# A change to a kernel

A Trainium2 kernel in raw Bass. Each change is traced through the code before it is run; then its result is given, and at the end why.

## The inputs

From the reference program:

~~~python
kernel_name = 'mk_adj_preln_d2_adj_512_28f7ba'
~~~

The reference program's inputs, by name, type and shape:

~~~text
x: float32 [128, 128, 512]
adj: float32 [128, 128]
L0_gnn_b: float32 [128]
L1_gnn_Wq: float32 [512, 512]
L1_gnn_bq: float32 [512]
L1_gnn_Wk: float32 [512, 512]
L1_gnn_bk: float32 [512]
L1_gnn_Wv: float32 [512, 512]
L1_gnn_bv: float32 [512]
~~~

## The kernel

This version passes the check below. Parts that the changes do not touch are left out, as marked.

~~~python
from contextlib import ExitStack
import numpy as np
import concourse.bass as bass
from concourse import mybir
ALU = mybir.AluOpType
ACT = mybir.ActivationFunctionType
F32 = mybir.dt.float32
F16 = mybir.dt.float16
U32 = mybir.dt.uint32
AX = mybir.AxisListType
P = 128
H, HD = 8, 64
GROUP = 4
RING = 8
H_SCALE = 2.0 ** 11
W_SCALE = 2.0 ** 14
P_SCALE = 2.0 ** -21
BIAS_SHARE = 2.0 ** -8
EXP_BITS = 0x7F800000
LOAD_AHEAD, MOMENTS_AHEAD, NORM_AHEAD, PREP_AHEAD, X1_AHEAD = 8, 6, 5, 4, 1
ATTN_BEHIND, OUT_BEHIND = 5, 6
def graph_layers(nc, x, adj, b0, wq, bq, wk, bk, wv, bv, out):
    B, N, D = x.shape
    assert N == P and D == H * HD and B % (2 * GROUP) == 0
    KC = D // P
    VW = HD + 1
    VP = HD + 2
    with ExitStack() as ctx:
# ... lines 29 to 32 left out
        def sem(name):
            return ctx.enter_context(nc.semaphore(name))
        ident = sb("ident", [P, P])
        ones = sb("ones", [P, P])
        adj_sb = sb("adj_sb", [P, P])
        mask8 = sb("mask8", [P, P])
        adjT = sb("adjT", [P, 2, P], F16)
        w_raw = sb("w_raw", [P, 3, KC, D])
        w16 = sb("w16", [P, 3, 2, KC, D], F16)
        bqk = sb("bqk", [P, 2, KC])
        b0_col = sb("b0_col", [P, 1])
        bv_rows = sb("bv_rows", [P, D])
        peak = sb("peak", [P, 4])
        peak_all = sb("peak_all", [P, 4])
        peak_min = sb("peak_min", [P, 4])
        pow2 = sb("pow2", [P, 4])
        pow2_inv = sb("pow2_inv", [P, 4])
        pow2_inv15 = sb("pow2_inv15", [P, 4])
        pow2_invx = sb("pow2_invx", [P, 4])
        up = sb("up", [P, 4])
        down = sb("down", [P, 4])
        undo = sb("undo", [P, 3])
        redo = sb("redo", [P, 2])
        score_scale = sb("score_scale", [P, 1])
        bqk_peak = sb("bqk_peak", [P, 2])
        w_peak = sb("w_peak", [P, 2])
        bqk_up = sb("bqk_up", [P, 2, KC])
# ... lines 60 to 65 left out
        y = sb("y", [P, 2, D])
        stats = sb("stats", [P, 2, 6])
        mean_var = sb("mean_var", [P, 2, 2])
        var_eps = sb("var_eps", [P, 2, 1])
        inv_std = sb("inv_std", [P, 2, 1])
        h_mul = sb("h_mul", [P, 2, 2])
        h_add = sb("h_add", [P, 2, 1])
        h32 = sb("h32", [P, 2, D])
        h16 = sb("h16", [P, 4, 2, D], F16)
        hT = sb("hT", [P, 2, 2, KC, GROUP, P], F16)
        a_max = sb("a_max", [P, RING, 1])
        c_col = sb("c_col", [P, RING, 1])
        qk32 = sb("qk32", [P, 2, GROUP * P])
        qkT = sb("qkT", [P, 2, 2, 2, KC, GROUP, P], F16)
        v16 = sb("v16", [P, 2, 2, GROUP, H, VP], F16)
        masked = sb("masked", [P, H, P])
        row_max = sb("row_max", [P, H])
        shifted = sb("shifted", [P, H, P])
        probs = sb("probs", [P, H, P])
        probsT = sb("probsT", [P, 2, H, P], F16)
        inv_sum = sb("inv_sum", [P, 2, H // 2])
        out_scale = sb("out_scale", [P, 2, H // 2])
        attn = sb("attn", [P, 2, D])
        proj = ps("proj", [P, 4, 512])
        A_BANK, V_BANK = 2, 3
        sc = ps("sc", [P, 2, 512])
        o_ps = ps("o_ps", [P, 2, 512])
# ... lines 93 to 101 stand in the diff
        hT_done = [sem(f"hT_done{i}") for i in range(GROUP)]
        a_ready, a_evac = sem("a_ready"), sem("a_evac")
        qk_ready, qk_evac, qk_head_done, qk_rest_done = sem("qk_ready"), sem("qk_evac"), sem("qk_head_done"), sem("qk_rest_done")
        v_ready, v_head_done, v_evac = sem("v_ready"), sem("v_head_done"), sem("v_evac")
        s_ready, masked_done, max_done, shifted_done, probs_done = (
            sem("s_ready"), sem("masked_done"), sem("max_done"), sem("shifted_done"), sem("probs_done"))
        pt_ready, pt_head_done, pt_evac = sem("pt_ready"), sem("pt_head_done"), sem("pt_evac")
        o_ready, inv_sum_done, out_scale_done, o_evac = sem("o_ready"), sem("inv_sum_done"), sem("out_scale_done"), sem("o_evac")
        c_done, xc_done, x1_done, y_done = sem("c_done"), sem("xc_done"), sem("x1_done"), sem("y_done")
        def wait(eng, s, count):
            if not isinstance(count, int) or count > 0:
                eng.wait_ge(s, count)
        def in_range(base, k):
# ... lines 115 to 127 stand in the diff
            for k in range(RING):
                slot(B - RING, k)
        block = ctx.enter_context(nc.Block())
        @block.sync
        def _(sp):
            def load(base, k):
                if in_range(base, k):
                    wait(sp, x1_done, base + k - RING + 1)
                    sp.dma_start(x_in[:, k % RING, :], x[base + k, :, :]).then_inc(x_loaded[k % RING], 16)
            def store(base, k):
                if in_range(base, k):
                    sp.wait_ge(y_done, base + k + 1)
# ... lines 140 to 153 stand in the diff
                    sp.dma_start_transpose(
                        hT[:, k // GROUP % 2, :, :, k % GROUP, :].rearrange("p s c n -> p (s c) n"),
                        h16[:, k % 4, :, :].rearrange("p s n -> p (s n)")).then_inc(hT_done[k % GROUP], 16)
            def slot(base, k):
                store(base, k - OUT_BEHIND)
                if isinstance(base, int) and in_range(base, k + PREP_AHEAD):
                    sp.wait_ge(h_rest_done, base + k + PREP_AHEAD + 1)
                    wait(sp, v_ready, base + k - k % GROUP)
                transpose(base, k + PREP_AHEAD)
                load(base, k + LOAD_AHEAD)
            for k in range(PREP_AHEAD):
                sp.wait_ge(h_rest_done, k + 1)
                transpose(0, k)
            slots(sp, slot)
            for k in range(-OUT_BEHIND, 0):
                store(B, k)
            for k in range(2):
                sp.wait_ge(y_stored[k], 16 * (B // 2))
        @block.gpsimd
        def _(pool):
            pool.memset(ident[:, :], 0.0).then_inc(ident_step, 1)
            pool.memset(minus_half[:, :], -0.5).then_inc(pool_const, 1)
            pool.memset(eps[:, :], 1e-5).then_inc(pool_const, 1)
            pool.memset(plus_minus[:, 0:1], H_SCALE).then_inc(pool_const, 1)
            pool.memset(plus_minus[:, 1:2], -H_SCALE).then_inc(pool_const, 1)
            pool.wait_ge(ident_step, 1)
            pool.affine_select(out=ident[:, :], in_=ident[:, :], compare_op=ALU.not_equal, fill=1.0, base=0,
                               pattern=[[-1, P]], channel_multiplier=1).then_inc(ident_step, 1)
            pool.wait_ge(pool_const, 4)
            def norm_scales(base, k):
                if in_range(base, k):
                    r = k % 2
                    m = base + k
                    pool.wait_ge(mv_done, m + 1)
                    pool.tensor_tensor(var_eps[:, r, :], mean_var[:, r, 1:2], eps[:, :], ALU.add).then_inc(norm_step, 1)
                    pool.wait_ge(norm_step, 3 * m + 1)
                    pool.tensor_tensor(inv_std[:, r, :], var_eps[:, r, :], minus_half[:, :],
                                       ALU.pow).then_inc(norm_step, 1)
                    pool.wait_ge(norm_step, 3 * m + 2)
                    wait(pool, h_head_done, m - 1)
                    wait(pool, h32_done, m - 1)
                    pool.tensor_tensor(h_mul[:, r, :], inv_std[:, r, :].to_broadcast([P, 2]), plus_minus[:, :],
                                       ALU.mult).then_inc(norm_step, 1)
                    pool.wait_ge(norm_step, 3 * m + 3)
                    pool.tensor_tensor(h_add[:, r, :], mean_var[:, r, 0:1], h_mul[:, r, 1:2],
                                       ALU.mult).then_inc(norm_done, 1)
            def rest(base, k):
                if in_range(base, k):
                    pool.wait_ge(h32_done, base + k + 1)
                    pool.wait_ge(h_head_done, base + k + 1)
                    if in_range(base, k - 4):
                        pool.wait_ge(a_ready, base + k - 3)
                        wait_transposed(pool, base, k - 4)
                    pool.tensor_tensor(h16[:, k % 4, 1, :], h32[:, k % 2, :], h16[:, k % 4, 0, :],
                                       ALU.subtract).then_inc(h_rest_done, 1)
            def finish(base, k):
                if in_range(base, k):
                    m = base + k
                    pool.wait_ge(o_evac, m + 1)
                    pool.wait_ge(x1_done, m + 1)
                    wait(pool, y_stored[k % 2], (m - k % 2) * 8)
                    pool.tensor_tensor(y[:, k % 2, :], attn[:, k % 2, :], x1[:, k % RING, :],
                                       ALU.add).then_inc(y_done, 1)
            def add_c(base, k):
                if in_range(base, k):
                    m = base + k
                    wait(pool, y_done, m - RING + 1)
                    wait(pool, x1_done, m)
                    pool.tensor_tensor(xbv[:, :], x_in[:, k % RING, :], bv_rows[:, :], ALU.add).then_inc(xc_done, 1)
                    pool.wait_ge(xc_done, m + 1)
                    pool.wait_ge(c_done, m + 1)
                    pool.tensor_tensor(x1[:, k % RING, :], xbv[:, :],
                                       c_col[:, k % RING, :].to_broadcast([P, D]), ALU.add).then_inc(x1_done, 1)
            def qk_rest(base, k, u):
                if in_range(base, k):
                    count = 2 * (base + k) + u % 2 + 1
                    pool.wait_ge(qk_evac, count)
# ... lines 231 to 247 stand in the diff
                rest(base, k + NORM_AHEAD)
                qk_rest(base, k, u)
# ... lines 250 to 256 stand in the diff
        def _(act):
            def normalise(base, k):
                if in_range(base, k):
                    m = base + k
                    act.wait_ge(norm_done, m + 1)
                    wait(act, h_rest_done, m - 1)
                    if in_range(base, k - 4):
                        act.wait_ge(a_ready, m - 3)
                        wait_transposed(act, base, k - 4)
                    args = dict(scale=h_mul[:, k % 2, 0:1], bias=h_add[:, k % 2, :])
                    nc.scalar.activation(h32[:, k % 2, :], x_in[:, k % RING, :], ACT.Relu, **args).then_inc(h32_done, 1)
                    nc.scalar.activation(h16[:, k % 4, 0, :], x_in[:, k % RING, :], ACT.Relu, **args).then_inc(h_head_done, 1)
# ... lines 269 to 274 stand in the diff
                    nc.scalar.activation(qk_place(k, u, 0), place, ACT.Identity, scale=P_SCALE, bias=bias).then_inc(qk_head_done, 1)
                    wait(act, qk_rest_done, count - 2)
                    nc.scalar.activation(qk32[:, u % 2, :], place, ACT.Identity, scale=P_SCALE, bias=bias).then_inc(qk_evac, 1)
            def v_head(base, k):
                if in_range(base, k):
                    act.wait_ge(v_ready, base + k + 1)
                    nc.scalar.activation(v16[:, 0, k // GROUP % 2, k % GROUP, :, 0:HD],
                                         proj[:, V_BANK, :].rearrange("p (h d) -> p h d", d=HD),
                                         ACT.Copy, scale=P_SCALE).then_inc(v_head_done, 1)
            def exps(base, k):
                if in_range(base, k):
                    m = base + k
                    act.wait_ge(shifted_done, m + 1)
                    wait(act, pt_ready, m)
                    nc.scalar.activation(probs[:, :, :], shifted[:, :, :], ACT.Exp, scale=HD ** -0.5).then_inc(probs_done, 1)
            def probs_head(base, k, banks=sc):
                if in_range(base, k):
                    m = base + k
# ... lines 293 to 316 stand in the diff
                u = 2 * (k % GROUP)
                v_head(base, k - 1)
                c_of(base, k + X1_AHEAD)
                normalise(base, k + NORM_AHEAD)
                qk_out(base, k, u)
# ... lines 322 to 332 stand in the diff
        def _(dve):
            def stats_of(base, k):
                if in_range(base, k):
                    m = base + k
                    dve.wait_ge(x_loaded[k % RING], 16 * 1 + (m - k % RING) * 2)
                    nc.vector.bn_stats(stats[:, k % 2, :], x_in[:, k % RING, :]).then_inc(bn_done, 1)
            def moments_wait(base, k):
                if in_range(base, k):
                    dve.wait_ge(bn_done, base + k + 1)
                    wait(dve, norm_done, base + k - 1)
            def moments_of(base, k):
                if in_range(base, k):
                    nc.vector.bn_aggr(mean_var[:, k % 2, :], stats[:, k % 2, :]).then_inc(mv_done, 1)
            def adjacency_out(base, k):
                if in_range(base, k):
                    m = base + k
                    dve.wait_ge(a_ready, m + 1)
                    wait(dve, c_done, m - RING + 1)
                    nc.vector.tensor_reduce(a_max[:, k % RING, :], proj[:, A_BANK, :], AX.X, ALU.max).then_inc(a_evac, 1)
            def v_rest(base, k):
                if in_range(base, k):
                    dve.wait_ge(v_head_done, base + k + 1)
                    nc.vector.scalar_tensor_tensor(
                        v16[:, 1, k // GROUP % 2, k % GROUP, :, 0:HD],
                        proj[:, V_BANK, :].rearrange("p (h d) -> p h d", d=HD), P_SCALE,
                        v16[:, 0, k // GROUP % 2, k % GROUP, :, 0:HD], ALU.mult, ALU.subtract).then_inc(v_evac, 1)
            def probs_rest(base, k, banks=sc):
# ... lines 360 to 373 stand in the diff
                    nc.vector.tensor_reduce(row_max[:, :], masked[:, :, :], AX.X, ALU.max).then_inc(max_done, 1)
                    dve.wait_ge(max_done, m + 1)
                    wait(dve, probs_done, m)
                    nc.vector.tensor_tensor(shifted[:, :, :], masked[:, :, :],
                                            row_max[:, :].unsqueeze(2).to_broadcast([P, H, P]), ALU.subtract).then_inc(shifted_done, 1)
            def attention_out(base, k):
                if in_range(base, k):
                    m = base + k
                    dve.wait_ge(o_ready, m + 1)
                    nc.vector.reciprocal(inv_sum[:, :, :], o_view[:, :, :, HD]).then_inc(inv_sum_done, 1)
                    dve.wait_ge(inv_sum_done, m + 1)
                    nc.vector.tensor_scalar(out_scale[:, :, :], inv_sum[:, :, :], undo[:, 2:3], None,
                                            ALU.mult).then_inc(out_scale_done, 1)
                    dve.wait_ge(out_scale_done, m + 1)
                    wait(dve, y_done, m - 1)
                    nc.vector.tensor_tensor(attn[:, k % 2, :].rearrange("p (t h d) -> p t h d", t=2, d=HD),
# ... lines 390 to 454 stand in the diff
                attention_out(base, k - OUT_BEHIND)
                stats_of(base, k + MOMENTS_AHEAD)
                moments_wait(base, k + MOMENTS_AHEAD)
# ... lines 458 to 472 stand in the diff
            def adjacency(base, k):
                if in_range(base, k):
                    pe.wait_ge(h_rest_done, base + k + 1)
                    wait(pe, a_evac, base + k)
                    for i, (s, t) in enumerate(PAIRS):
                        last = nc.tensor.matmul(proj[:, A_BANK, :], adjT[:, s, :], h16[:, k % 4, t, :],
                                                start=(i == 0), stop=(i == 2))
                    last.then_inc(a_ready, 1)
            def qk_chunk(base, k, u):
                if in_range(base, k):
# ... lines 483 to 488 stand in the diff
                        for i, (s, t) in enumerate(PAIRS):
                            last = nc.tensor.matmul(proj[:, u % 2, :], w16[:, j, s, c, col * P:(col + 1) * P],
                                                    hT[:, k // GROUP % 2, t, c, :, :].rearrange("p g n -> p (g n)"),
                                                    start=(c == 0 and i == 0), stop=(c == KC - 1 and i == 2))
# ... lines 493 to 498 stand in the diff
                            last = nc.tensor.matmul(proj[:, V_BANK, :], hT[:, k // GROUP % 2, s, c, k % GROUP, :],
                                                    w16[:, 2, t, c, :], start=(c == 0 and i == 0),
                                                    stop=(c == KC - 1 and i == 2))
                    last.then_inc(v_ready, 1)
            def scores(base, k, banks=sc, in_tail=False):
                if in_range(base, k):
                    m = base + k
                    pe.wait_ge(qk_rest_done, 2 * (m - k % GROUP + GROUP))
                    if not in_tail:
                        wait(pe, pt_evac, m)
                    for c in range(KC):
                        for i, (s, t) in enumerate(PAIRS):
                            for half in range(2):
                                rows = slice(half * HD, half * HD + HD)
                                last = nc.tensor.matmul(banks[:, half, c * P:(c + 1) * P],
                                                        qkT[rows, k // GROUP % 2, s, 0, c, k % GROUP, :],
                                                        qkT[rows, k // GROUP % 2, t, 1, c, k % GROUP, :],
                                                        start=(i == 0), stop=(i == 2))
                    last.then_inc(s_ready, 1)
            def probs_transposed(base, k, banks=sc):
                if in_range(base, k):
                    pe.wait_ge(probs_done, base + k + 1)
                    for i in range(H):
                        last = nc.tensor.transpose(banks[:, i // 4, i % 4 * P:(i % 4 + 1) * P], probs[:, i, :], ident[:, :])
                    last.then_inc(pt_ready, 1)
            def probs_times_v(base, k):
                if in_range(base, k):
                    m = base + k
                    pe.wait_ge(pt_evac, m + 1)
                    pe.wait_ge(v_evac, m + 1)
                    wait(pe, o_evac, m)
                    for h in range(H):
                        for i, (s, t) in enumerate(PAIRS):
                            w = HD if t else VW
                            last = nc.tensor.matmul(o_view[:, h // 4, h % 4, 0:w], probsT[:, s, h % 2 * 4 + h // 2, :],
                                                    v16[:, t, k // GROUP % 2, k % GROUP, h, 0:w],
                                                    start=(i == 0), stop=(i == 2))
                    last.then_inc(o_ready, 1)
            pe.wait_ge(ident_step, 2)
            pe.wait_ge(adj_loaded, 16)
            nc.tensor.transpose(proj[:, A_BANK, 0:P], adj_sb[:, :], ident[:, :]).then_inc(adjT_ready, 1)
# ... lines 540 to 546 stand in the diff
                qk_chunk(base, k, u)
                qk_chunk(base, k, u + 1)
                probs_transposed(base, k - ATTN_BEHIND)
                adjacency(base, k + PREP_AHEAD)
                v_rows(base, k)
                probs_times_v(base, k - ATTN_BEHIND)
# ... lines 553 to 564 stand in the diff
    import concourse.bacc as _bacc
    from concourse.bass_utils import run_bass_kernel_spmd as _run
    nc = _bacc.Bacc("TRN2", target_bir_lowering=False, num_devices=1)
    arrays, args = {}, []
    for name in _INS:
        a = np.ascontiguousarray(inputs[name])
        arrays[f"in_{name}"] = a
        args.append(nc.dram_tensor(f"in_{name}", a.shape, mybir.dt.from_np(a.dtype), kind="ExternalInput").ap())
    out = nc.dram_tensor("out_x", inputs["x"].shape, F32, kind="ExternalOutput").ap()
    graph_layers(nc, *args, out)
    r = _run(nc, [arrays], core_ids=[0])
    return r.results[0]["out_x"]
~~~

## The check

Each version is built for the chip and then run in the instruction-level simulator with its race detector on. The run must end, and the outputs must be finite and agree with the reference within bounds. A version can fail by a data race, a semaphore race, a deadlock, NaN or inf, wrong values, a read of memory that it has not written, or a refusal by the build. The simulator fills memory that was never written with NaN and refuses most reads of bytes that still belong to an earlier tile.

## Change 1, to the kernel above

~~~diff
--- before.py
+++ after.py
@@ -93,9 +93,12 @@
         o_view = o_ps[:, :, 0:H // 2 * VW].rearrange("p t (h e) -> p t h e", e=VW)
         x_loaded = [sem(f"x_loaded{i}") for i in range(RING)]
         y_stored = [sem(f"y_stored{i}") for i in range(2)]
-        adj_loaded, w_loaded, bias_loaded = sem("adj_loaded"), sem("w_loaded"), sem("bias_loaded")
+        adj_loaded, bias_loaded = sem("adj_loaded"), sem("bias_loaded")
+        w_loaded = [sem(f"w_loaded{j}") for j in range(3)]
         ident_step, pool_const = sem("ident_step"), sem("pool_const")
         peak_done, peak_all_done, scale_step, scale_done = sem("peak_done"), sem("peak_all_done"), sem("scale_step"), sem("scale_done")
+        w_peak_done, down_done, undo_done, redo_done, bias_done, score_scale_done = (
+            sem("w_peak_done"), sem("down_done"), sem("undo_done"), sem("redo_done"), sem("bias_done"), sem("score_scale_done"))
         mask_done, adjT_ready, heads_done, rests_done = sem("mask_done"), sem("adjT_ready"), sem("heads_done"), sem("rests_done")
         bn_done, mv_done, norm_step, norm_done = sem("bn_done"), sem("mv_done"), sem("norm_step"), sem("norm_done")
         h32_done, h_head_done, h_rest_done = sem("h32_done"), sem("h_head_done"), sem("h_rest_done")
@@ -115,13 +118,16 @@
             return not isinstance(base, int) or 0 <= base + k < B
         def qk_place(k, u, part):
             return qkT[:, k // GROUP % 2, part, u // KC, u % KC, :, :].rearrange("p g n -> p (g n)")
+        MATRICES = (3, 0, 2, 1)
         TAIL = [(B, k) for k in range(-ATTN_BEHIND, 0)]
-        pairs_of_banks = (sc, proj)
+        pairs_of_banks = (sc, proj[:, 0:2, :], proj[:, 2:4, :])
         def wait_transposed(eng, base, k):
             eng.wait_ge(hT_done[k % GROUP], 4 * (base + k - k % GROUP) + 16)
-        def slots(eng, slot):
+        def slots(eng, slot, after_first=None):
             for k in range(RING):
                 slot(0, k)
+                if k == 0 and after_first:
+                    after_first()
             with eng.Fori(RING, B - 2 * RING + 1, RING) as base:
                 for k in range(RING):
                     slot(base, k)
@@ -140,14 +146,11 @@
                     sp.dma_start(out[base + k, :, :], y[:, k % 2, :]).then_inc(y_stored[k % 2], 16)
             load(0, 0)
             sp.dma_start(adj_sb[:, :], adj).then_inc(adj_loaded, 16)
-            load(0, 1)
-            for j, w in enumerate((wq, wk, wv)):
-                sp.dma_start(w_raw[:, j, :, :], w.rearrange("(c p) n -> p c n", p=P)).then_inc(w_loaded, 16)
-            sp.dma_start(b0_col[:, :], b0.rearrange("(p a) -> p a", a=1)).then_inc(bias_loaded, 16)
-            sp.dma_start(bqk[:, 0, :], bq.rearrange("(c p) -> p c", p=P), allow_slow_non_contiguous=True).then_inc(bias_loaded, 16)
-            sp.dma_start(bqk[:, 1, :], bk.rearrange("(c p) -> p c", p=P), allow_slow_non_contiguous=True).then_inc(bias_loaded, 16)
-            sp.dma_start(bv_rows[:, :], bv.partition_broadcast(P)).then_inc(bias_loaded, 16)
-            for k in range(2, LOAD_AHEAD):
+            for k in range(1, PREP_AHEAD):
+                load(0, k)
+            for j, w in ((0, wq), (2, wv), (1, wk)):
+                sp.dma_start(w_raw[:, j, :, :], w.rearrange("(c p) n -> p c n", p=P)).then_inc(w_loaded[j], 16)
+            for k in range(PREP_AHEAD, LOAD_AHEAD):
                 load(0, k)
             def transpose(base, k):
                 if in_range(base, k):
@@ -231,17 +234,26 @@
                     pool.wait_ge(qk_head_done, count)
                     pool.tensor_tensor(qk_place(k, u, 1), qk32[:, u % 2, :], qk_place(k, u, 0),
                                        ALU.subtract).then_inc(qk_rest_done, 1)
+            def peak_over_rows(i):
+                c = MATRICES[i]
+                pool.wait_ge(peak_done, i + 1)
+                pool.partition_all_reduce(peak_all[:, c:c + 1], peak[:, c:c + 1], P,
+                                          bass.bass_isa.ReduceOp.max).then_inc(peak_all_done, 1)
             norm_scales(0, 0)
-            pool.wait_ge(peak_done, 6)
-            pool.partition_all_reduce(peak_all[:, :], peak[:, :], P, bass.bass_isa.ReduceOp.max).then_inc(peak_all_done, 1)
-            for k in range(MOMENTS_AHEAD):
-                if k:
-                    norm_scales(0, k)
-                if k < NORM_AHEAD:
-                    rest(0, k)
+            peak_over_rows(0)
+            rest(0, 0)
+            for k in range(1, PREP_AHEAD):
+                norm_scales(0, k)
+                rest(0, k)
+            peak_over_rows(1)
+            norm_scales(0, 4)
+            norm_scales(0, 5)
+            peak_over_rows(2)
+            rest(0, 4)
             pool.wait_ge(bias_loaded, 64)
             for k in range(X1_AHEAD):
                 add_c(0, k)
+            assert (NORM_AHEAD, MOMENTS_AHEAD) == (5, 6)
             def slot(base, k):
                 u = 2 * (k % GROUP)
                 add_c(base, k + X1_AHEAD)
@@ -250,7 +262,7 @@
                 finish(base, k - OUT_BEHIND)
                 norm_scales(base, k + MOMENTS_AHEAD)
                 qk_rest(base, k, u + 1)
-            slots(pool, slot)
+            slots(pool, slot, after_first=lambda: peak_over_rows(3))
             for k in range(-OUT_BEHIND, 0):
                 finish(B, k)
         @block.scalar
@@ -269,6 +281,8 @@
             def qk_out(base, k, u):
                 if in_range(base, k):
                     count = 2 * (base + k) + u % 2 + 1
+                    if isinstance(base, int) and base == 0 and k % GROUP % 2 == 0 and k < GROUP:
+                        act.wait_ge(bias_done, u // KC + 1)
                     act.wait_ge(qk_ready, count)
                     place = proj[:, u % 2, :]
                     bias = bqk_up[:, u // KC, u % KC:u % KC + 1]
@@ -293,24 +307,33 @@
                     act.wait_ge(pt_ready, m + 1)
                     wait(act, o_ready, m)
                     nc.scalar.activation(probsT[:, 0, :, :].rearrange("p h n -> p (h n)"),
-                                         banks[:, 0:2, :].rearrange("p t n -> p (t n)"), ACT.Copy).then_inc(pt_head_done, 1)
+                                         banks[:, :, :].rearrange("p t n -> p (t n)"), ACT.Copy).then_inc(pt_head_done, 1)
             def c_of(base, k):
                 if in_range(base, k):
                     m = base + k
+                    if isinstance(base, int) and m == 0:
+                        act.wait_ge(down_done, 1)
                     act.wait_ge(a_evac, m + 1)
                     wait(act, x1_done, m - RING + 1)
                     nc.scalar.activation(c_col[:, k % RING, :], a_max[:, k % RING, :], ACT.Relu, scale=down[:, 3:4],
                                          bias=b0_col[:, :]).then_inc(c_done, 1)
+            def w_head(j, batch):
+                act.wait_ge(scale_done, batch + 1)
+                nc.scalar.activation(w16[:, j, 0, :, :], w_raw[:, j, :, :], ACT.Identity, scale=up[:, j:j + 1]).then_inc(heads_done, 1)
+            act.dma_start(b0_col[:, :], b0.rearrange("(p a) -> p a", a=1)).then_inc(bias_loaded, 16)
+            act.dma_start(bqk[:, 0, :], bq.rearrange("(c p) -> p c", p=P), allow_slow_non_contiguous=True).then_inc(bias_loaded, 16)
+            act.dma_start(bqk[:, 1, :], bk.rearrange("(c p) -> p c", p=P), allow_slow_non_contiguous=True).then_inc(bias_loaded, 16)
+            act.dma_start(bv_rows[:, :], bv.partition_broadcast(P)).then_inc(bias_loaded, 16)
             normalise(0, 0)
-            act.wait_ge(scale_done, 2)
+            act.wait_ge(scale_done, 1)
             act.wait_ge(adjT_ready, 1)
             nc.scalar.activation(adjT[:, 0, :], proj[:, A_BANK, 0:P], ACT.Identity, scale=up[:, 3:4]).then_inc(heads_done, 1)
-            for j in range(3):
-                nc.scalar.activation(w16[:, j, 0, :, :], w_raw[:, j, :, :], ACT.Identity, scale=up[:, j:j + 1]).then_inc(heads_done, 1)
-            for k in range(1, NORM_AHEAD):
+            for k in range(1, PREP_AHEAD):
                 normalise(0, k)
+            w_head(0, 1)
+            normalise(0, 4)
+            w_head(2, 2)
             act.wait_ge(bias_loaded, 64)
-            act.wait_ge(scale_done, 6)
             for k in range(X1_AHEAD):
                 c_of(0, k)
             def slot(base, k):
@@ -322,11 +345,11 @@
                 exps(base, k - ATTN_BEHIND)
                 qk_out(base, k, u + 1)
                 probs_head(base, k - ATTN_BEHIND)
-            slots(act, slot)
+            slots(act, slot, after_first=lambda: w_head(1, 3))
             v_head(B, -1)
             exps(*TAIL[0])
             for i, graph in enumerate(TAIL):
-                probs_head(*graph, pairs_of_banks[i % 2])
+                probs_head(*graph, pairs_of_banks[i % 3])
                 if i + 1 < len(TAIL):
                     exps(*TAIL[i + 1])
         @block.vector
@@ -360,14 +383,14 @@
                 if in_range(base, k):
                     dve.wait_ge(pt_head_done, base + k + 1)
                     nc.vector.tensor_tensor(probsT[:, 1, :, :].rearrange("p h n -> p (h n)"),
-                                            banks[:, 0:2, :].rearrange("p t n -> p (t n)"),
+                                            banks[:, :, :].rearrange("p t n -> p (t n)"),
                                             probsT[:, 0, :, :].rearrange("p h n -> p (h n)"), ALU.subtract).then_inc(pt_evac, 1)
             def softmax_shift(base, k, banks=sc):
                 if in_range(base, k):
                     m = base + k
                     wait(dve, shifted_done, m)
                     dve.wait_ge(s_ready, m + 1)
-                    nc.vector.scalar_tensor_tensor(masked[:, :, :], banks[:, 0:2, :].rearrange("p t (h n) -> p (t h) n", n=P),
+                    nc.vector.scalar_tensor_tensor(masked[:, :, :], banks[:, :, :].rearrange("p t (h n) -> p (t h) n", n=P),
                                                    score_scale[:, :], mask8[:, :].unsqueeze(1).to_broadcast([P, H, P]),
                                                    ALU.mult, ALU.add).then_inc(masked_done, 1)
                     dve.wait_ge(masked_done, m + 1)
@@ -390,65 +413,90 @@
                                             o_view[:, :, :, 0:HD],
                                             out_scale[:, :, :].unsqueeze(3).to_broadcast([P, 2, H // 2, HD]),
                                             ALU.mult).then_inc(o_evac, 1)
-            stats_of(0, 0)
-            moments_wait(0, 0)
-            moments_of(0, 0)
-            dve.wait_ge(adj_loaded, 16)
-            nc.vector.tensor_reduce(peak[:, 3:4], adj_sb[:, :], AX.X, ALU.max, apply_absolute_value=True).then_inc(peak_done, 1)
-            nc.vector.tensor_scalar(mask8[:, :], adj_sb[:, :], 0.0, -8e9, ALU.is_equal, ALU.mult).then_inc(mask_done, 1)
-            nc.vector.memset(v16[:, 0, :, :, :, HD:VW].rearrange("p a g h e -> p (a g h) e"), 1.0).then_inc(mask_done, 1)
-            dve.wait_ge(w_loaded, 48)
-            for j in range(3):
-                nc.vector.tensor_reduce(w_peak[:, j:j + 1] if j < 2 else peak[:, 2:3],
-                                        w_raw[:, j, :, :].rearrange("p c n -> p (c n)"), AX.X, ALU.max,
-                                        apply_absolute_value=True).then_inc(peak_done, 1)
-            dve.wait_ge(bias_loaded, 64)
-            nc.vector.tensor_reduce(bqk_peak[:, :], bqk[:, :, :], AX.X, ALU.max, apply_absolute_value=True).then_inc(peak_done, 1)
-            dve.wait_ge(peak_done, 5)
-            nc.vector.scalar_tensor_tensor(peak[:, 0:2], bqk_peak[:, :], BIAS_SHARE, w_peak[:, :], ALU.mult, ALU.max).then_inc(peak_done, 1)
-            dve.wait_ge(peak_all_done, 1)
-            nc.vector.tensor_scalar(peak_min[:, :], peak_all[:, :], 2.0 ** -40, None, ALU.max).then_inc(scale_step, 1)
-            dve.wait_ge(scale_step, 1)
-            nc.vector.tensor_scalar(pow2[:, :].bitcast(U32), peak_min[:, :].bitcast(U32), EXP_BITS, None,
-                                    ALU.bitwise_and).then_inc(scale_step, 1)
-            dve.wait_ge(scale_step, 2)
-            nc.vector.reciprocal(pow2_inv[:, :], pow2[:, :]).then_inc(scale_step, 1)
-            dve.wait_ge(scale_step, 3)
-            nc.vector.tensor_scalar(pow2_inv15[:, :], pow2_inv[:, :], 1.5, None, ALU.mult).then_inc(scale_step, 1)
-            dve.wait_ge(scale_step, 4)
-            nc.vector.tensor_scalar(pow2_invx[:, :].bitcast(U32), pow2_inv15[:, :].bitcast(U32), EXP_BITS, None,
-                                    ALU.bitwise_and).then_inc(scale_step, 1)
-            dve.wait_ge(scale_step, 5)
-            nc.vector.tensor_scalar(up[:, :], pow2_invx[:, :], W_SCALE, None, ALU.mult).then_inc(scale_done, 1)
-            nc.vector.tensor_scalar(down[:, :], pow2[:, :], 1.0 / (W_SCALE * H_SCALE), None, ALU.mult).then_inc(scale_done, 1)
-            dve.wait_ge(scale_done, 2)
-            nc.vector.tensor_scalar(undo[:, :], down[:, 0:3], 1.0 / P_SCALE, None, ALU.mult).then_inc(scale_done, 1)
-            nc.vector.tensor_scalar(redo[:, :], up[:, 0:2], H_SCALE * P_SCALE, None, ALU.mult).then_inc(scale_done, 1)
-            dve.wait_ge(scale_done, 4)
-            nc.vector.tensor_tensor(score_scale[:, :], undo[:, 0:1], undo[:, 1:2], ALU.mult).then_inc(scale_done, 1)
-            nc.vector.tensor_tensor(bqk_up[:, :, :], bqk[:, :, :], redo[:, :].unsqueeze(2).to_broadcast([P, 2, KC]),
-                                    ALU.mult).then_inc(scale_done, 1)
-            dve.wait_ge(heads_done, 1)
-            nc.vector.scalar_tensor_tensor(adjT[:, 1, :], proj[:, A_BANK, 0:P], up[:, 3:4], adjT[:, 0, :],
-                                           ALU.mult, ALU.subtract).then_inc(rests_done, 1)
-            for k in range(1, GROUP):
+            def moments(k):
                 stats_of(0, k)
                 moments_wait(0, k)
                 moments_of(0, k)
-            for j in range(3):
-                dve.wait_ge(heads_done, j + 2)
+            def w_peak_of(j, i):
+                dve.wait_ge(w_loaded[j], 16)
+                flat = w_raw[:, j, :, :].rearrange("p c n -> p (c n)")
+                if j == 2:
+                    nc.vector.tensor_reduce(peak[:, 2:3], flat, AX.X, ALU.max, apply_absolute_value=True).then_inc(peak_done, 1)
+                    return
+                nc.vector.tensor_reduce(w_peak[:, j:j + 1], flat, AX.X, ALU.max, apply_absolute_value=True).then_inc(w_peak_done, 1)
+                dve.wait_ge(w_peak_done, 2 + j)
+                nc.vector.scalar_tensor_tensor(peak[:, j:j + 1], bqk_peak[:, j:j + 1], BIAS_SHARE, w_peak[:, j:j + 1],
+                                               ALU.mult, ALU.max).then_inc(peak_done, 1)
+            def scales_of(i):
+                c = slice(MATRICES[i], MATRICES[i] + 1)
+                dve.wait_ge(peak_all_done, i + 1)
+                nc.vector.tensor_scalar(peak_min[:, c], peak_all[:, c], 2.0 ** -40, None, ALU.max).then_inc(scale_step, 1)
+                dve.wait_ge(scale_step, 5 * i + 1)
+                nc.vector.tensor_scalar(pow2[:, c].bitcast(U32), peak_min[:, c].bitcast(U32), EXP_BITS, None,
+                                        ALU.bitwise_and).then_inc(scale_step, 1)
+                dve.wait_ge(scale_step, 5 * i + 2)
+                nc.vector.reciprocal(pow2_inv[:, c], pow2[:, c]).then_inc(scale_step, 1)
+                dve.wait_ge(scale_step, 5 * i + 3)
+                nc.vector.tensor_scalar(pow2_inv15[:, c], pow2_inv[:, c], 1.5, None, ALU.mult).then_inc(scale_step, 1)
+                dve.wait_ge(scale_step, 5 * i + 4)
+                nc.vector.tensor_scalar(pow2_invx[:, c].bitcast(U32), pow2_inv15[:, c].bitcast(U32), EXP_BITS, None,
+                                        ALU.bitwise_and).then_inc(scale_step, 1)
+                dve.wait_ge(scale_step, 5 * i + 5)
+                nc.vector.tensor_scalar(down[:, c], pow2[:, c], 1.0 / (W_SCALE * H_SCALE), None, ALU.mult).then_inc(down_done, 1)
+                nc.vector.tensor_scalar(up[:, c], pow2_invx[:, c], W_SCALE, None, ALU.mult).then_inc(scale_done, 1)
+            def projection_scales(j, i):
+                dve.wait_ge(down_done, i + 1)
+                nc.vector.tensor_scalar(undo[:, j:j + 1], down[:, j:j + 1], 1.0 / P_SCALE, None, ALU.mult).then_inc(undo_done, 1)
+                if j < 2:
+                    dve.wait_ge(scale_done, i + 1)
+                    nc.vector.tensor_scalar(redo[:, j:j + 1], up[:, j:j + 1], H_SCALE * P_SCALE, None, ALU.mult).then_inc(redo_done, 1)
+                    dve.wait_ge(redo_done, j + 1)
+                    nc.vector.tensor_scalar(bqk_up[:, j, :], bqk[:, j, :], redo[:, j:j + 1], None, ALU.mult).then_inc(bias_done, 1)
+            def w_rest(j, i):
+                dve.wait_ge(heads_done, i + 1)
                 nc.vector.scalar_tensor_tensor(w16[:, j, 1, :, :].rearrange("p c n -> p (c n)"),
                                                w_raw[:, j, :, :].rearrange("p c n -> p (c n)"), up[:, j:j + 1],
                                                w16[:, j, 0, :, :].rearrange("p c n -> p (c n)"),
                                                ALU.mult, ALU.subtract).then_inc(rests_done, 1)
-            for k in range(GROUP, MOMENTS_AHEAD):
-                stats_of(0, k)
-                moments_wait(0, k)
-                moments_of(0, k)
-            for k in range(PREP_AHEAD):
-                adjacency_out(0, k)
+            moments(0)
+            dve.wait_ge(adj_loaded, 16)
+            nc.vector.tensor_reduce(peak[:, 3:4], adj_sb[:, :], AX.X, ALU.max, apply_absolute_value=True).then_inc(peak_done, 1)
+            moments(1)
+            scales_of(0)
+            moments(2)
+            dve.wait_ge(scale_done, 1)
+            dve.wait_ge(heads_done, 1)
+            nc.vector.scalar_tensor_tensor(adjT[:, 1, :], proj[:, A_BANK, 0:P], up[:, 3:4], adjT[:, 0, :],
+                                           ALU.mult, ALU.subtract).then_inc(rests_done, 1)
+            nc.vector.tensor_scalar(mask8[:, :], adj_sb[:, :], 0.0, -8e9, ALU.is_equal, ALU.mult).then_inc(mask_done, 1)
+            nc.vector.memset(v16[:, 0, :, :, :, HD:VW].rearrange("p a g h e -> p (a g h) e"), 1.0).then_inc(mask_done, 1)
+            moments(3)
+            dve.wait_ge(bias_loaded, 64)
+            nc.vector.tensor_reduce(bqk_peak[:, :], bqk[:, :, :], AX.X, ALU.max, apply_absolute_value=True).then_inc(w_peak_done, 1)
+            w_peak_of(0, 1)
+            adjacency_out(0, 0)
+            adjacency_out(0, 1)
+            scales_of(1)
+            w_peak_of(2, 2)
+            w_rest(0, 1)
+            projection_scales(0, 1)
+            moments(4)
+            adjacency_out(0, 2)
+            scales_of(2)
+            adjacency_out(0, 3)
+            w_rest(2, 2)
+            projection_scales(2, 2)
+            moments(5)
             dve.wait_ge(mask_done, 2)
-            dve.wait_ge(scale_done, 6)
+            dve.wait_ge(undo_done, 2)
+            def k_scales():
+                w_peak_of(1, 3)
+                scales_of(3)
+                projection_scales(1, 3)
+                w_rest(1, 3)
+                dve.wait_ge(undo_done, 3)
+                nc.vector.tensor_tensor(score_scale[:, :], undo[:, 0:1], undo[:, 1:2], ALU.mult).then_inc(score_scale_done, 1)
+                dve.wait_ge(score_scale_done, 1)
             def slot(base, k):
                 softmax_shift(base, k - ATTN_BEHIND)
                 v_rest(base, k - 1)
@@ -458,15 +506,17 @@
                 adjacency_out(base, k + PREP_AHEAD)
                 moments_of(base, k + MOMENTS_AHEAD)
                 probs_rest(base, k - ATTN_BEHIND)
-            slots(dve, slot)
+            slots(dve, slot, after_first=k_scales)
             v_rest(B, -1)
+            softmax_shift(*TAIL[0], pairs_of_banks[0])
             attention_out(B, -OUT_BEHIND)
-            softmax_shift(*TAIL[0], pairs_of_banks[0])
             for i, graph in enumerate(TAIL):
                 if i + 1 < len(TAIL):
-                    softmax_shift(*TAIL[i + 1], pairs_of_banks[(i + 1) % 2])
-                probs_rest(*graph, pairs_of_banks[i % 2])
-                attention_out(*graph)
+                    softmax_shift(*TAIL[i + 1], pairs_of_banks[(i + 1) % 3])
+                probs_rest(*graph, pairs_of_banks[i % 3])
+                if i:
+                    attention_out(*TAIL[i - 1])
+            attention_out(*TAIL[-1])
         @block.tensor
         def _(pe):
             PAIRS = ((0, 0), (0, 1), (1, 0))
@@ -483,6 +533,8 @@
                     if u == 0:
                         for i in range(GROUP):
                             wait_transposed(pe, base, k + i)
+                    if isinstance(base, int) and base == 0 and k < GROUP:
+                        pe.wait_ge(rests_done, 2 if u < KC else 4)
                     wait(pe, qk_evac, 2 * (base + k) - 1 + u % 2)
                     j, col = u // KC, u % KC
                     for c in range(KC):
@@ -493,6 +545,8 @@
                     last.then_inc(qk_ready, 1)
             def v_rows(base, k):
                 if in_range(base, k):
+                    if isinstance(base, int) and base + k == 0:
+                        pe.wait_ge(rests_done, 3)
                     wait(pe, v_evac, base + k)
                     for c in range(KC):
                         for i, (s, t) in enumerate(PAIRS):
@@ -540,7 +594,6 @@
             pe.wait_ge(rests_done, 1)
             for k in range(PREP_AHEAD):
                 adjacency(0, k)
-            pe.wait_ge(rests_done, 4)
             def slot(base, k):
                 u = 2 * (k % GROUP)
                 scores(base, k - ATTN_BEHIND)
@@ -553,12 +606,16 @@
             slots(pe, slot)
             scores(*TAIL[0])
             pe.wait_ge(qk_evac, 2 * B)
+            scores(*TAIL[1], pairs_of_banks[1], in_tail=True)
             for i, (base, k) in enumerate(TAIL):
-                if i + 1 < len(TAIL):
-                    if i:
+                probs_transposed(base, k, pairs_of_banks[i % 3])
+                if i + 2 < len(TAIL):
+                    if i == 0:
+                        pe.wait_ge(a_evac, B)
+                        pe.wait_ge(v_evac, B)
+                    else:
                         pe.wait_ge(pt_evac, base + k)
-                    scores(*TAIL[i + 1], pairs_of_banks[(i + 1) % 2], in_tail=True)
-                probs_transposed(base, k, pairs_of_banks[i % 2])
+                    scores(*TAIL[i + 2], pairs_of_banks[(i + 2) % 3], in_tail=True)
                 probs_times_v(base, k)
 _INS = ["x", "adj", "L0_gnn_b", "L1_gnn_Wq", "L1_gnn_bq", "L1_gnn_Wk", "L1_gnn_bk", "L1_gnn_Wv", "L1_gnn_bv"]
 def kernel(**inputs):
~~~

### Trace

1. The diff in order.
   - Semaphores: `w_loaded` becomes a list of three. `w_peak_done`, `down_done`, `undo_done`, `redo_done`, `bias_done` and `score_scale_done` are new.
   - Helpers: `MATRICES = (3, 0, 2, 1)`, three tail bank pairs (`sc`, `proj` 0-1, `proj` 2-3), and `slots(..., after_first)`.
   - SP: loads 1 to 3 go before wq, wv, wk. The bias loads move to the ACT queue.
   - Pool: the one `partition_all_reduce` splits into `peak_over_rows(0..3)`, and the prelude is reordered.
   - ACT: `bias_done` and `down_done` waits, `w_head`, and reordered normalises.
   - DVE: `moments`, `w_peak_of`, `scales_of`, `projection_scales`, `w_rest`, a new prelude order, `k_scales` after slot 0, and a reordered tail.
   - PE: `rests_done` waits move into `qk_chunk` and `v_rows`. The tail runs two graphs of scores ahead.

2. Load semaphores. Each `w_loaded[j]` gets a single 16 and is awaited with 16. `bias_loaded` gets four times 16 from ACT, and every wait is for 64, the full total. By the Trainium skill's DMA page, only a full count shows that data landed, and 64 here needs all four transfers. This part is sound.

3. Numbers of the peak chain. `peak_done`: adj gives 1, `w_peak_of(0, 1)` 2, `w_peak_of(2, 2)` 3, `w_peak_of(1, 3)` 4. `peak_over_rows(i)` waits i + 1 and takes column `MATRICES[i]`, giving 3, 0, 2, 1: the column just written each time. `w_peak_done`: `bqk_peak` 1, wq 2, wk 3, against `2 + j`, which is 2 and 3. They agree.

4. Numbers of the scale chain. `scale_step` gets five per batch, against waits 5i + 1 to 5i + 5. `heads_done`: adjT 1, wq 2, wv 3, wk 4, against `w_rest` waits of i + 1, that is 2, 3, 4. `rests_done` runs in the same order. PE waits 2 for u < 4 (j = 0), 4 for u of 4 to 7 (j = 1), and 3 in `v_rows`. `bias_done` is 1 for j = 0 and 2 for j = 1; `qk_out` waits 1 at k = 0 and 2 at k = 2. `undo_done` is q 1, v 2, k 3; the waits are 2 and 3. All counts match the columns they guard.

5. Does the new prelude order on Pool, ACT and DVE always advance? The first stretch:
   - DVE `moments(0)` gives `mv_done` 1, the adj peak gives `peak_done` 1, and `moments(1)` gives `mv_done` 2.
   - Pool `norm_scales(0, 0)` gives `norm_done` 1, then `peak_over_rows(0)` gives `peak_all_done` 1.
   - DVE `scales_of(0)` then passes, and ACT forms `adjT` head (`heads_done` 1).
   - DVE `moments(2)` needs `norm_done` 1; met. The adjT rest gives `rests_done` 1. `moments(3)` needs `norm_done` 2, from Pool `norm_scales(0, 1)`, which follows `rest(0, 0)`; ACT `normalise(0, 0)` feeds that. `mv_done` reaches 4.

6. Second stretch.
   - DVE `w_peak_of(0, 1)` gives `peak_done` 2. `adjacency_out(0, 0)` and `(0, 1)` need `a_ready` 1 and 2; PE gets `h_rest_done` 1 and 2 from Pool's loop. Met.
   - Pool finishes k = 3 (`mv_done` 4 met) and `peak_over_rows(1)` gives `peak_all_done` 2, so DVE `scales_of(1)` passes, with `scale_done` 2.
   - ACT `w_head(0, 1)` gives `heads_done` 2; DVE `w_peak_of(2, 2)` gives `peak_done` 3, then `w_rest(0, 1)`, `projection_scales(0, 1)`.
   - DVE `moments(4)` needs `norm_done` 3; met. `mv_done` becomes 5.

7. Third stretch: do Pool's `norm_scales(0, 5)` and DVE's `scales_of(2)` fit?
   - Pool's order is `peak_over_rows(1)`, `norm_scales(0, 4)`, `norm_scales(0, 5)`, `peak_over_rows(2)`.
   - `norm_scales(0, 4)` executes `pool.wait_ge(mv_done, m + 1)` with 5; met. Its `h_head_done` and `h32_done` waits are 3, met by ACT's `normalise(0, 2)`.
   - `norm_scales(0, 5)` executes the same wait with 6.
   - `mv_done` has one increment in the printed code, in `moments_of`. The sixth comes from DVE's `moments(5)`.
   - DVE's order is `moments(4)`, `adjacency_out(0, 2)`, `scales_of(2)`, `adjacency_out(0, 3)`, `w_rest(2, 2)`, `projection_scales(2, 2)`, `moments(5)`.
   - `scales_of(2)` opens with `dve.wait_ge(peak_all_done, i + 1)`, that is 3.
   - The third increment of `peak_all_done` is in `peak_over_rows(2)`, which Pool reaches only after `norm_scales(0, 5)`.

   So Pool holds at `mv_done` 5 of 6 and DVE at `peak_all_done` 2 of 3. Each needed increment lies behind the other engine's wait in its own stream.

8. Could that circle open by another path? `moments` is called with 0 to 5 once each, and the slots start at `MOMENTS_AHEAD` = 6, so no earlier call supplies graph 5. `in_range(0, 5)` holds, since B is a multiple of 8, so the wait is emitted. The Trainium skill's architecture page says each engine has its own instruction stream, and its PSUM page calls the VectorE and GpSimdE queues strict FIFO; nothing behind either wait can be taken first.

   The removed order had neither problem: one all-reduce came right after `norm_scales(0, 0)`, and later `norm_scales` had no reduction behind them. What else stops: ACT at `w_head(2, 2)` (`scale_done` 3 never comes), PE before `a_evac` 4.

9. Does anything fail before that? The DMAs of bias on ACT precede any compute there. The read of `up[:, 3:4]` by ACT follows `scale_done` 1, and DVE's read of `proj` bank 2 for the adjT rest is ended by `rests_done` 1 before PE's `adjacency` writes the bank. `down[:, 3:4]` in `c_of` is behind `down_done` 1. Single-column operands in `scales_of`, and `bqk_up[:, j, :]` with a `[P, 1]` scalar, are ordinary VectorE forms. No earlier fault is shown.

10. The tail, briefly. Bank pairs `proj[:, 0:2, :]` and `proj[:, 2:4, :]` keep the two-bank shape that `banks[:, :, :]` needs. PE waits `qk_evac` 2B before the first pair and `a_evac` B and `v_evac` B before the second. The run does not get that far.

11. Weighing. The circle between Pool and DVE in the prelude holds on every schedule and at fixed counts (`mv_done` 5 against 6, `peak_all_done` 2 against 3). No race or unwritten read was found ahead of it. The forecast is that the run stops in the prelude with Pool, DVE, ACT and PE all waiting.

Verdict before the run: it deadlocks (chance of passing: 3 in 100).

### Result

The version deadlocked.

~~~text
DeadlockException: Deadlock detected!
simulate(): machine quiescent with 19 timeline(s) still parked — deadlock:
  core 0 I-1260: parked on SemWait { wait: SyncWait { sync_type: semaphore, id: 120, ant_name: Some("scale_done"), wait_mode: sem_ge_imm, wait_value: Some(3), wait_reg: None }, receive_overhead_ns: 8 }
  core 0 I-2029: parked on SemWait { wait: SyncWait { sync_type: semaphore, id: 118, ant_name: Some("peak_all_done"), wait_mode: sem_ge_imm, wait_value: Some(3), wait_reg: None }, receive_overhead_ns: 7 }
  core 0 I-2793: parked on SemWait { wait: SyncWait { sync_type: semaphore, id: 137, ant_name: Some("h_rest_done"), wait_mode: sem_ge_imm, wait_value: Some(5), wait_reg: None }, receive_overhead_ns: 12 }
[cut]
~~~

## Trying a fix

Step 7 found it: `peak_all_done` 3 is DVE's wait in `scales_of(2)`, `scale_done` 3 is ACT's in `w_head(2, 2)`, and `h_rest_done` 5 needs Pool's later `rest(0, 4)`. The rest is cut. Pool must run `peak_over_rows(2)` before `norm_scales(0, 5)`.

~~~diff
--- before.py
+++ after.py
@@ -248,6 +248,6 @@
             peak_over_rows(1)
             norm_scales(0, 4)
+            peak_over_rows(2)
             norm_scales(0, 5)
-            peak_over_rows(2)
             rest(0, 4)
             pool.wait_ge(bias_loaded, 64)
~~~

`peak_over_rows(2)` needs `peak_done` 3, which precedes `moments(4)` on DVE, so `scales_of(2)` and `w_head(2, 2)` pass. `w_rest(2, 2)` needs `heads_done` 3, and ACT's `normalise(0, 4)` before it needs only `norm_done` 5, so `moments(5)` raises `mv_done` to 6. The k batch and the three-pair tail now run for the first time; their printed counts close, which leaves the left-out lines as the risk. Chance of passing: 88 in 100.

The patched version passed the check.

The run confirms that the swap cures the deadlock; the patched version was not run on a chip. All of the split prelude is kept; only `norm_scales(0, 5)` gives up its place ahead of the third reduction. In the forecast, "needs only `norm_done` 5" is false: `normalise(0, 4)` also waits for `h_rest_done` 3, `a_ready` 1 and graph 0's transpose, which were all met. "Pool must run" is too strict: by the printed code, DVE running `moments(5)` before `scales_of(2)` would open the circle as well, since `moments(5)` needs only `norm_done` 4 from Pool (not run).

## Why change 1 failed

The deciding rule comes from the code and the Trainium skill's PSUM page: the VectorE and GpSimdE queues are strict FIFO, so an increment behind a blocked wait cannot come early. Before the change, Pool's only reduction stood ahead of every `norm_scales` but the first, so no wait for later moments could hold it back. A chip would hang too, since the counts can never be met (not run).

The trace in hindsight. The forecast was right, and by the real cause, which step 7 found. Two slips. In step 6, `h_rest_done` 1 comes from `rest(0, 0)`, which Pool runs before its loop; only the 2 comes from the loop. In step 8, "PE before `a_evac` 4" names a later wait. PE passes `adjacency(0, 3)` with `a_evac` 3 and reaches slot 0, where `adjacency(0, 4)` first executes `pe.wait_ge(h_rest_done, base + k + 1)`, which is 5; the printed I-2793 is that wait or SP's equal one. The deadlock message confirms the parked DVE and ACT waits of steps 7 and 8. The patched version supports the prelude counts of steps 3 to 6 and the tail of step 10, in simulation.

To carry over. When a change splits or reorders work on in-order queues, write the queues side by side and check, for each wait, that its increment does not lie behind a wait that can be met, directly or through other queues, only after the wait being checked.
